# A change to a kernel

A Trainium2 kernel in raw Bass. Each change is traced through the code before it is run; then its result is given, and at the end why.

## The inputs

From the reference program:

~~~python
kernel_name = 'mk_gnn_preln_d2_gnn_r8_03b80a'
~~~

The reference program's inputs, by name, type and shape:

~~~text
x: float32 [6250, 256]
src: int32 [200000]
dst: int32 [200000]
edge_attr_16: float32 [200000, 16]
edge_type_8: int32 [200000]
L0_gnn_W1: float32 [256, 256]
L0_gnn_b1: float32 [256]
L0_gnn_W2: float32 [256, 256]
L0_gnn_b2: float32 [256]
L0_gnn_eps: float32 [1]
L1_gnn_weight: float32 [8, 256, 256]
L1_gnn_h_bias: float32 [256]
L1_gnn_loop_weight: float32 [256, 256]
~~~

## The kernel

This version passes the check below. Parts that the changes do not touch are left out, as marked.

~~~python
import concourse.bass as bass
from concourse import mybir
from contextlib import ExitStack
F32 = mybir.dt.float32
I32 = mybir.dt.int32
ALU = mybir.AluOpType
ACT = mybir.ActivationFunctionType
AX = mybir.AxisListType
def later(n, least):
    return not isinstance(n, int) or n >= least
def gnn_program(nc, x, src, dst, edge_type, W1, b1, W2, b2, eps, Wrel, rel_bias, Wloop, out):
    N, D = x.shape
    E, = src.shape
    R = Wrel.shape[0]
    P = 128
    C = D // P
    KT = 8
    GE = KT * P
    NG = -(-E // GE)
    TAIL = E - (NG - 1) * GE
    TAIL_P = TAIL // KT
    NB = 2
    GB = NG // NB
    SLOTS = 4
# ... lines 25 to 38 stand in the diff
    NCH = R * D // 512
    RC = 512 // D
    assert NG == NB * GB and NG == SLOTS * ROUNDS and TAIL % KT == 0 and (NT - 1) % (2 * ST) == 0
    assert NOWHERE > N + W and NCH == 4 and C == 2
    h0_rows = nc.dram_tensor("h0_rows", (N, D), F32, kind="Internal").ap()
    msg_rows = nc.dram_tensor("msg_rows", (N, R * D), F32, kind="Internal").ap()
    msg_table = msg_rows.rearrange("n (r d) -> (n r) d", r=R)
    rest_rows = nc.dram_tensor("rest_rows", (N, D), F32, kind="Internal").ap()
    with ExitStack() as ctx:
        def sb(name, shape, dt=F32):
            return ctx.enter_context(nc.sbuf_tensor(name, shape, dt))
        def sem(name):
            return ctx.enter_context(nc.semaphore(name))
        sums = sb("sums", [P, C, ACC])
        rows = sb("rows", [P, SLOTS, KT, D])
# ... lines 54 to 59 stand in the diff
        base_i = sb("base_i", [P, NG], I32)
        check = sb("check", [P, 4])
        in_windows = sb("in_windows", [P, 1], I32)
        iota_i = sb("iota_i", [P, W], I32)
        iota_w = sb("iota_w", [P, W])
        window = sb("window", [P, W])
        part_i = sb("part_i", [P, 1], I32)
        part_f = sb("part_f", [P, 1])
        ident = sb("ident", [P, P])
        first = sb("first", [P, P])
        w1 = sb("w1", [P, C, D])
        w2 = sb("w2", [P, C, D])
        wrel = sb("wrel", [P, C, R, D])
        wloop = sb("wloop", [P, C, D])
        b1_c = sb("b1_c", [P, C])
        b2_r = sb("b2_r", [P, D])
        bias_r = sb("bias_r", [P, D])
        eps1 = sb("eps1", [P, 1])
        lneps = sb("lneps", [P, 1])
        xin = sb("xin", [P, 2, ST, D])
        h_out = sb("h_out", [P, 2, ST, D])
        stats = sb("stats", [P, 2, ST, 6])
        meanvar = sb("meanvar", [P, 2, ST, 2])
# ... lines 83 to 98 stand in the diff
        s_lists = sem("s_lists")
        s_float = sem("s_float")
        s_const = sem("s_const")
        s_iota = sem("s_iota")
        s_ident = sem("s_ident")
        s_weights = sem("s_weights")
        s_eps_in = sem("s_eps_in")
        s_eps = sem("s_eps")
        s_listT = sem("s_listT")
        s_listC = sem("s_listC")
# ... lines 109 to 111 left out
        s_viol = sem("s_viol")
        s_max = sem("s_max")
        s_maxT = sem("s_maxT")
        s_flag = sem("s_flag")
        s_xin = [sem(f"s_xin{n}") for n in range(2)]
# ... lines 117 to 122 left out
        s_h0t = sem("s_h0t")
        s_self = sem("s_self")
        s_h0st = [sem(f"s_h0st{n}") for n in range(2)]
        s_free = [sem(f"s_free{n}") for n in range(SLOTS)]
        s_idx = [sem(f"s_idx{n}") for n in range(SLOTS)]
        s_rows = [sem(f"s_rows{n}") for n in range(SLOTS)]
        s_onehot = sem("s_onehot")
        s_group = sem("s_group")
# ... lines 131 to 140 stand in the diff
        s_x1b = sem("s_x1b")
        s_stats3 = sem("s_stats3")
        s_mv3 = sem("s_mv3")
        s_std3 = sem("s_std3")
        s_rstd3 = sem("s_rstd3")
        s_shift3 = sem("s_shift3")
        s_h1 = sem("s_h1")
        s_h1tp = sem("s_h1tp")
        s_h1t = sem("s_h1t")
        s_msg = [sem(f"s_msg{n}") for n in range(NCH)]
# ... lines 151 to 163 stand in the diff
        def set_of(rows_ap, n):
            return rows_ap[bass.ds(n * ST * P, ST * P), :].rearrange(set_rows, p=P)
        @block.sync
        def _(sp):
            for n in range(2):
                sp.dma_start(xin[:, n], set_of(x, n)).then_inc(s_xin[n], 16)
            for to, of in ((eps1[:], eps.partition_broadcast(P)), (b2_r[:], b2.partition_broadcast(P)),
                           (bias_r[:], rel_bias.partition_broadcast(P)),
                           (w1[:], W1.rearrange("(k p) d -> p k d", p=P)),
# ... lines 173 to 176 left out
                sp.dma_start(to, of).then_inc(s_weights, 16)
            sp.dma_start(b1_c[:], b1.rearrange("(o p) -> p o", p=P), allow_slow_non_contiguous=True
                         ).then_inc(s_weights, 16)
            sp.wait_ge(s_pad, 1)
            for raw, flat in ((src_raw, src), (type_raw, edge_type), (dst_raw, dst)):
                g = 0
                for b, m in ((0, GB), (1, GB - 2), (1, 1)):
                    p0 = g - GB * b
                    sp.dma_start(raw[p0:p0 + m, b, :],
                                 flat[g * GE:(g + m) * GE].rearrange("(g e) -> g e", e=GE)).then_inc(s_lists, 16)
                    g += m
                sp.dma_start(raw[GB - 1:GB, 1, 0:TAIL],
                             flat[(NG - 1) * GE:E].rearrange("(g e) -> g e", g=1)).then_inc(s_lists, 16)
            def h0_set(i, n, s, tiles, then):
                sp.wait_ge(s_h0, n + 1)
# ... lines 192 to 255 stand in the diff
            nc.gpsimd.iota(part_i[:], pattern=[[0, 1]], base=0, channel_multiplier=1).then_inc(s_const, 1)
            nc.gpsimd.memset(src_raw, 0)
            nc.gpsimd.memset(type_raw, 0)
            nc.gpsimd.memset(dst_raw, NOWHERE).then_inc(s_pad, 1)
# ... lines 260 to 264 left out
            nc.gpsimd.tensor_scalar(to_msg_f, src_f, float(R), None, ALU.mult).then_inc(s_float, 1)
            pool.wait_ge(s_float, 3)
            nc.gpsimd.tensor_tensor(to_msg_f, to_msg_f, type_f, ALU.add).then_inc(s_float, 1)
            pool.wait_ge(s_float, 4)
            nc.gpsimd.tensor_copy(dst_f, dst_raw).then_inc(s_float, 1)
# ... lines 270 to 289 stand in the diff
            def h0_set(i, n, s, tiles):
                act.wait_ge(s_mv, n + 1)
                nc.scalar.activation(std[:, s, 0:tiles], meanvar[:, s, 0:tiles, 1], ACT.Sqrt,
                                     bias=lneps[:]).then_inc(s_std, 1)
                act.wait_ge(s_shift, n + 1)
                if later(n, 2):
                    act.wait_ge(s_h0t, n - 1)
                    act.wait_ge(s_h0st[s], 16 * i)
                for t in range(tiles):
                    last = nc.scalar.activation(h_out[:, s, t], xin[:, s, t], ACT.Relu,
                                                bias=shift[:, s, t:t + 1], scale=rstd[:, s, t:t + 1])
                last.then_inc(s_h0, 1)
# ... lines 302 to 304 left out
            with act.Fori(1, PAIRS) as i:
                for s in range(2):
                    h0_set(i, 2 * i + s, s, ST)
            h0_set(PAIRS, SETS, 0, 1)
            for n in range(3 * NB * 2):
                a, b, h = n // (NB * 2), n // 2 % NB, n % 2
                act.wait_ge(s_listT, n + 1)
                to = idx_all[:, a] if a < 2 else dst_all[:]
# ... lines 313 to 388 stand in the diff
                dve.wait_ge(s_xin[s], 16 * (i + 1))
                for t in range(tiles):
                    last = nc.vector.bn_stats(stats[:, s, t], xin[:, s, t])
                last.then_inc(s_stats, 1)
                dve.wait_ge(s_stats, n + 1)
                dve.sem_inc(s_pass["dve"], 1)
                for t in range(tiles):
                    last = nc.vector.bn_aggr(meanvar[:, s, t], stats[:, s, t])
                last.then_inc(s_mv, 1)
            def stage_norm(n, s, tiles):
                dve.wait_ge(s_std, n + 1)
                nc.vector.reciprocal(rstd[:, s, 0:tiles], std[:, s, 0:tiles]).then_inc(s_rstd, 1)
                dve.wait_ge(s_rstd, n + 1)
                nc.vector.scalar_tensor_tensor(out=shift[:, s, 0:tiles], in0=meanvar[:, s, 0:tiles, 0],
                                               scalar=-1.0, in1=rstd[:, s, 0:tiles],
                                               op0=ALU.mult, op1=ALU.mult).then_inc(s_shift, 1)
            def stage_self(n, s, tiles):
                at = n * (ST * P) if tiles == ST else LAST
                dve.wait_ge(s_h0t, n + 1)
                for c in range(C):
                    last = nc.vector.tensor_scalar(sums[:, c, bass.ds(at, tiles * P)],
                                                   bank[2 * s + c][:, 0:tiles * P], eps1[:], None, ALU.mult)
# ... lines 411 to 416 stand in the diff
            nc.vector.tensor_copy(iota_w[:], iota_i[:])
            nc.vector.tensor_copy(part_f[:], part_i[:]).then_inc(s_iota, 1)
            dve.wait_ge(s_iota, 2)
            nc.vector.memset(first[0:1, :], 1.0)
            nc.vector.tensor_scalar(ident[:], iota_w[:], part_f[:], None, ALU.is_equal).then_inc(s_ident, 1)
            dve.wait_ge(s_weights, 16 * NCONST)
# ... lines 423 to 440 left out
            nc.vector.tensor_copy(base_i[:], bank[0][:, 0:NG]).then_inc(s_base_c, 1)
            dve.wait_ge(s_base_c, 1)
            nc.vector.tensor_tensor(local[:, 0:NG], dst_all[:], base_f[:].unsqueeze(2).broadcast_to([P, NG, KT]),
                                    ALU.subtract).then_inc(s_local, 1)
            dve.wait_ge(s_local, 1)
            mid = onehot[:, 0:2].rearrange("p q k w -> p (q k w)")[:, 0:NG * KT].rearrange("p (g k) -> p g k", k=KT)
            nc.vector.tensor_scalar(mid, local[:, 0:NG], -(W - 1) / 2, None, ALU.add).then_inc(s_viol, 1)
            dve.wait_ge(s_viol, 1)
            nc.vector.tensor_reduce(check[:, 0:1], mid[:, 0:NG - 1], axis=AX.XY, op=ALU.max,
                                    apply_absolute_value=True)
            nc.vector.tensor_reduce(check[0:TAIL_P, 2:3], mid[0:TAIL_P, NG - 1], axis=AX.X, op=ALU.max,
# ... lines 452 to 463 stand in the diff
                    onehot[:, q], nodes.unsqueeze(1).broadcast_to([P, KT, W]),
                    dests.rearrange("p g k -> p (g k)").unsqueeze(2).broadcast_to([P, KT, W]), ALU.is_equal)
# ... lines 466 to 472 stand in the diff
                    with dve.Fori(0, ROUNDS) as i:
# ... lines 474 to 484 stand in the diff
                    with dve.Fori(0, ROUNDS) as i:
                        for b in range(SLOTS):
                            g = SLOTS * i + b
                            nc.vector.tensor_scalar(window[:], iota_w[:], -float(W), None, ALU.add
                                                    ).then_inc(s_window, 1)
                            with dve.Fori(0, NT) as w:
                                n = g * NT + w
                                dve.wait_ge(s_window, n + g + (layer * NG * (NT + 1) + 1))
                                nc.vector.tensor_scalar(window[:], window[:], float(W), None, ALU.add
                                                        ).then_inc(s_window, 1)
                                dve.wait_ge(s_window, n + g + (layer * NG * (NT + 1) + 2))
                                one_hots(0, window[:], dst_all[:, bass.ds(g, 1), :]).then_inc(s_onehot, 1)
                                dve.wait_ge(s_group, n + (done + 1))
                                dve.wait_ge(s_added, n + (done + FREE_BANKS))
                                add(0, w * W).then_inc(s_added, 1)
# ... lines 500 to 577 stand in the diff
                pe.sem_inc(s_free[b], 1)
            pe.wait_ge(s_ident, 1)
            def turn_h0(n, s, tiles):
                pe.wait_ge(s_h0, n + 1)
                if later(n, 2):
                    pe.wait_ge(s_self, n - 1)
                for t in range(tiles):
                    for c in range(C):
                        last = nc.tensor.transpose(bank[2 * s + c][:, t * P:(t + 1) * P],
                                                   h_out[:, s, t, c * P:(c + 1) * P], ident[:])
                last.then_inc(s_h0t, 1)
# ... lines 589 to 595 left out
            for flat, ready in ((src_f, 1), (to_msg_f, 4), (dst_f, 5)):
                pe.wait_ge(s_float, ready)
                for b in range(NB):
                    for h in range(2):
                        if n >= 4:
                            pe.wait_ge(s_listC, n - 3)
                        for k in range(4):
                            last = nc.tensor.transpose(bank[4 + n % 4][:, k * GB:(k + 1) * GB],
                                                       flat[0:GB, b, 4 * h + k:GE:KT], ident[0:GB, 0:GB])
                        last.then_inc(s_listT, 1)
                        n += 1
            pe.wait_ge(s_listC, n)
            pe.wait_ge(s_self, SETS + 1)
            nc.tensor.matmul(bank[0][:, 0:NG], first[:], dst_all[:, :, 0], start=True, stop=True
                             ).then_inc(s_base, 1)
# ... lines 611 to 617 stand in the diff
                    for c in range(C):
# ... lines 619 to 634 stand in the diff
                        for b in range(SLOTS):
                            g = SLOTS * i + b
                            with pe.Fori(0, NT) as w:
                                pe.wait_ge(s_rows[b], 16 * KT * i + 16 * KT * (layer * ROUNDS + 1))
# ... lines 639 to 720 stand in the diff
    import numpy as _np
    import concourse.bacc as _bacc
    from concourse import mybir as _mybir
# ... lines 724 to 734 left out
~~~

## The check

Each version is built for the chip and then run in the instruction-level simulator with its race detector on. The run must end, and the outputs must be finite and agree with the reference within bounds. A version can fail by a data race, a semaphore race, a deadlock, NaN or inf, wrong values, a read of memory that it has not written, or a refusal by the build. The simulator fills memory that was never written with NaN and refuses most reads of bytes that still belong to an earlier tile.

## Change 1, to the kernel above

~~~diff
--- before.py
+++ after.py
@@ -25,14 +25,18 @@
     ROUNDS = NG // SLOTS
     W = P
     NT = -(-N // P)
-    LAST = N - P
-    OVER = (NT - 1) * P - LAST
+    LAST = (NT - 1) * P
+    LEFT = N - LAST
+    SPLIT = LEFT // 16 * 16
+    EARLY = NT - 3
     ACC = N + W
     ST = 4
     SETS = (NT - 1) // ST
     PAIRS = SETS // 2
     FREE_BANKS = 2
     NCONST = 9
+    PLAN = 6
+    MSG_BANK = (5, 6, 7, 5)
     NOWHERE = 1 << 14
     HALF = 0.5 ** 0.5
     LN_EPS = 1e-5
@@ -54,6 +58,14 @@
         onehot = sb("onehot", [P, 2, KT, W])
         idx_all = sb("idx_all", [P, 2, NG, KT], I32)
         idx = sb("idx", [P, SLOTS, KT], I32)
+        ready = sb("ready", [1, NG])
+        ready_i = sb("ready_i", [1, NG], I32)
+        done_f = sb("done_f", [1, NG + 1])
+        tile_i = sb("tile_i", [1, NG + 1], I32)
+        turn_i = sb("turn_i", [1, NG], I32)
+        ones = sb("ones", [1, NG])
+        steps_back = sb("steps_back", [P, NG])
+        zeros = sb("zeros", [P, C, P])
         dst_all = sb("dst_all", [P, NG, KT])
         local = sb("local", [P, NG + 1, KT])
         base_f = sb("base_f", [P, NG])
@@ -83,16 +95,22 @@
         std = sb("std", [P, 2, ST])
         rstd = sb("rstd", [P, 2, ST])
         shift = sb("shift", [P, 2, ST])
-        hidden = sb("hidden", [P, 2, C, P])
-        x1 = sb("x1", [P, 2, D])
-        h1t = sb("h1t", [P, 2, C, P])
-        msg = sb("msg", [P, 2, R * D])
+        hidden = sb("hidden", [P, C, P])
+        x1 = sb("x1", [P, D])
+        h1t = sb("h1t", [P, C, P])
+        msg = sb("msg", [P, R * D])
+        turned = sb("turned", [P, C, P])
+        x_in = sb("x_in", [P, D])
+        x_b2 = sb("x_b2", [P, D])
+        x1_bias = sb("x1_bias", [P, D])
+        rest = sb("rest", [P, D])
+        h1 = sb("h1", [P, D])
+        out_sb = sb("out_sb", [P, D])
         room = [rows[:, n].rearrange("p k (b f) -> p (k b f)", b=1) for n in range(SLOTS)]
         def as_blocks(ap):
             return ap.rearrange("p (b e) -> p b e", b=NB)
         src_raw, type_raw, dst_raw = (as_blocks(room[n].bitcast(I32)) for n in (0, 1, 2))
         src_f, type_f, to_msg_f, dst_f = (as_blocks(room[n]) for n in (3, 0, 1, 0))
-        final = msg[:, :, 0:C * ST * P].rearrange("p s (c n) -> p s c n", c=C)
         psum = ctx.enter_context(nc.psum_tensor("psum", [P, 8, 512], F32))
         bank = [psum[:, n] for n in range(8)]
         s_pad = sem("s_pad")
@@ -131,10 +149,11 @@
         s_added = sem("s_added")
         s_window = sem("s_window")
         s_sums = sem("s_sums")
-        s_zero = sem("s_zero")
-        s_x3 = [sem(f"s_x3{n}") for n in range(2)]
+        s_plan = sem("s_plan")
+        s_x = sem("s_x")
         s_y1 = sem("s_y1")
         s_hid = sem("s_hid")
+        s_zero = sem("s_zero")
         s_y2 = sem("s_y2")
         s_xb = sem("s_xb")
         s_x1 = sem("s_x1")
@@ -151,13 +170,13 @@
         s_msgc = [sem(f"s_msgc{n}") for n in range(NCH)]
         s_loop = sem("s_loop")
         s_rest = sem("s_rest")
-        s_msgst = [sem(f"s_msgst{n}") for n in range(2)]
-        s_restst = [sem(f"s_restst{n}") for n in range(2)]
-        s_rin = [sem(f"s_rin{n}") for n in range(2)]
+        s_msgst = sem("s_msgst")
+        s_restst = sem("s_restst")
+        s_rin = sem("s_rin")
         s_fin = sem("s_fin")
         s_fint = sem("s_fint")
         s_out = sem("s_out")
-        s_outst = [sem(f"s_outst{n}") for n in range(2)]
+        s_outst = sem("s_outst")
         s_pass = {e: sem(f"s_pass_{e}") for e in ("pool", "act", "dve")}
         set_rows = "(t p) d -> p t d"
         block = ctx.enter_context(nc.Block())
@@ -192,64 +211,28 @@
                 if tiles == ST:
                     sp.dma_start(set_of(h0_rows, n), h_out[:, s]).then_inc(s_h0st[s], 16)
                 else:
-                    sp.dma_start(h0_rows[LAST + OVER:N, :], h_out[OVER:P, s, 0]).then_inc(s_h0st[s], 16)
+                    for a, z in ((0, SPLIT), (SPLIT, LEFT)):
+                        sp.dma_start(h0_rows[LAST + a:LAST + z, :], h_out[a:z, s, 0]).then_inc(s_h0st[s], 16)
                 if then == ST:
                     sp.dma_start(xin[:, s], set_of(x, n + 2)).then_inc(s_xin[s], 16)
                 elif then:
-                    sp.dma_start(xin[:, s, 0], x[LAST:N, :]).then_inc(s_xin[s], 16)
+                    sp.dma_start(xin[0:LEFT, s, 0], x[LAST:N, :]).then_inc(s_xin[s], 16)
             with sp.Fori(0, PAIRS - 1) as i:
                 for s in range(2):
                     h0_set(i, 2 * i + s, s, ST, ST)
             h0_set(PAIRS - 1, SETS - 2, 0, ST, 1)
             h0_set(PAIRS - 1, SETS - 1, 1, ST, 0)
             h0_set(PAIRS, SETS, 0, 1, 0)
-            def tile_x(j, s, at):
-                sp.dma_start(xin[:, s, 0], x[at:at + P, :] if isinstance(at, int) else x[bass.ds(at, P), :]
-                             ).then_inc(s_x3[s], 16)
-            def tile_out(j, s, at, skip=0):
-                here = (lambda a: a[at + skip:at + P, :]) if isinstance(at, int) else (
-                    lambda a: a[bass.ds(at, P), :])
-                for n in range(NCH):
-                    sp.wait_ge(s_msgc[n], j + 1)
-                sp.dma_start(here(msg_rows), msg[skip:P, s]).then_inc(s_msgst[s], 16)
-                sp.wait_ge(s_rest, j + 1)
-                sp.dma_start(here(rest_rows), xin[skip:P, s, 3]).then_inc(s_restst[s], 16)
-            sp.wait_ge(s_h0t, SETS + 1)
-            tile_x(0, 0, 0)
-            sp.wait_ge(s_xb, 1)
-            tile_x(1, 1, P)
-            with sp.Fori(0, (NT - 3) // 2) as i:
-                for s in range(2):
-                    sp.wait_ge(s_xb, 2 * i + s + 2)
-                    tile_x(2 * i + s + 2, s, (2 * i + s + 2) * P)
-                    tile_out(2 * i + s, s, (2 * i + s) * P)
-            sp.wait_ge(s_xb, NT - 1)
-            tile_x(NT - 1, 0, LAST)
-            tile_out(NT - 3, 0, (NT - 3) * P)
-            tile_out(NT - 2, 1, (NT - 2) * P)
-            tile_out(NT - 1, 0, LAST, OVER)
-            def out_set(n, s, tiles, then):
-                sp.wait_ge(s_out, n + 1)
-                if tiles == ST:
-                    sp.dma_start(set_of(out, n), h_out[:, s]).then_inc(s_outst[s], 16)
-                else:
-                    sp.dma_start(out[LAST + OVER:N, :], h_out[OVER:P, s, 0]).then_inc(s_outst[s], 16)
-                if then == ST:
-                    sp.dma_start(xin[:, s], set_of(rest_rows, n + 2)).then_inc(s_rin[s], 16)
-                elif then:
-                    sp.dma_start(xin[:, s, 0], rest_rows[LAST:N, :]).then_inc(s_rin[s], 16)
-            sp.wait_ge(s_restst[0], 16 * (NT + 1) // 2)
-            sp.wait_ge(s_restst[1], 16 * (NT // 2))
-            for n in range(2):
-                sp.dma_start(xin[:, n], set_of(rest_rows, n)).then_inc(s_rin[n], 16)
-            with sp.Fori(0, PAIRS - 1) as i:
-                for s in range(2):
-                    out_set(2 * i + s, s, ST, ST)
-            out_set(SETS - 2, 0, ST, 1)
-            out_set(SETS - 1, 1, ST, 0)
-            out_set(SETS, 0, 1, 0)
-            sp.wait_ge(s_outst[0], 16 * (PAIRS + 1))
-            sp.wait_ge(s_outst[1], 16 * PAIRS)
+            def feed(layer):
+                with sp.Fori(0, ROUNDS) as i:
+                    for b in range(SLOTS):
+                        sp.wait_ge(s_free[b], i + (layer * ROUNDS + 1))
+                        sp.dma_start(idx[:, b], idx_all[:, layer, bass.ds(SLOTS * i + b, 1), :].rearrange(
+                            "p g k -> p (g k)")).then_inc(s_idx[b], 16)
+            sp.wait_ge(s_listC, 4)
+            feed(0)
+            sp.wait_ge(s_listC, 8)
+            feed(1)
         @block.gpsimd
         def _(pool):
             nc.gpsimd.iota(iota_i[:], pattern=[[1, W]], base=0, channel_multiplier=0)
@@ -270,20 +253,18 @@
             def gather(layer, table):
                 with pool.Fori(0, ROUNDS) as i:
                     for b in range(SLOTS):
-                        pool.wait_ge(s_idx[b], i + (layer * ROUNDS + 1))
+                        pool.wait_ge(s_idx[b], 16 * i + 16 * (layer * ROUNDS + 1))
                         pool.sem_inc(s_pass["pool"], 1)
                         for k in range(KT):
                             pool.indirect_dma_start(
                                 out=rows[:, b, k], out_offset=None, in_=table,
                                 in_offset=bass.IndirectOffsetOnAxis(ap=idx[:, b, k:k + 1], axis=0),
                             ).then_inc(s_rows[b], 16)
-            pool.wait_ge(s_h0st[0], 16 * (PAIRS + 1))
+            pool.wait_ge(s_h0st[0], 16 * (PAIRS + 2))
             pool.wait_ge(s_h0st[1], 16 * PAIRS)
+            pool.wait_ge(s_listT, 12)
             gather(0, h0_rows)
-            pool.wait_ge(s_y1, NT)
-            nc.gpsimd.memset(sums[:], 0.0).then_inc(s_zero, 1)
-            pool.wait_ge(s_msgst[0], 16 * (NT + 1) // 2)
-            pool.wait_ge(s_msgst[1], 16 * (NT // 2))
+            pool.wait_ge(s_msgst, 16 * (NT + 1))
             gather(1, msg_table)
         @block.scalar
         def _(act):
@@ -313,76 +294,76 @@
                 nc.scalar.copy(to[:, b * GB:(b + 1) * GB, 4 * h:4 * h + 4].rearrange("p g k -> p k g"),
                                bank[4 + n % 4][:, 0:4 * GB].rearrange("p (k g) -> p k g", k=4)
                                ).then_inc(s_listC, 1)
-            act.wait_ge(s_listC, 12)
-            def feed(layer):
+            act.wait_ge(s_weights, 16 * NCONST)
+            act.wait_ge(s_plan, PLAN)
+            early = act.value_load(tile_i[0:1, NG:NG + 1], min_val=0, max_val=EARLY)
+            act.dma_start(x_in[:], x[0:P, :]).then_inc(s_x, 16)
+            def load(to, rows_ap, j, count):
+                if isinstance(j, int) and j == NT - 1:
+                    act.dma_start(to[0:LEFT], rows_ap[LAST:N, :]).then_inc(count, 16)
+                elif not isinstance(j, int) or j < NT:
+                    act.dma_start(to[:], rows_ap[bass.ds(j * P, P), :]).then_inc(count, 16)
+            def store(rows_ap, j, of, count):
+                if isinstance(j, int) and j == NT - 1:
+                    for a, z in ((0, SPLIT), (SPLIT, LEFT)):
+                        act.dma_start(rows_ap[LAST + a:LAST + z, :], of[a:z]).then_inc(count, 16)
+                else:
+                    act.dma_start(rows_ap[bass.ds(j * P, P), :], of[:]).then_inc(count, 16)
+            def messages(j, n):
+                act.wait_ge(s_msg[n], j + 1)
+                nc.scalar.copy(msg[:, 512 * n:512 * (n + 1)], bank[MSG_BANK[n]]).then_inc(s_msgc[n], 1)
+            def dense(j, g, done):
+                act.wait_ge(s_y1, j + 1)
+                for o in range(C):
+                    last = nc.scalar.activation(hidden[:, o], bank[4][:, o * P:(o + 1) * P], ACT.Relu,
+                                                bias=b1_c[:, o:o + 1])
+                last.then_inc(s_hid, 1)
+                nc.scalar.copy(sums[:, :, bass.ds(j * P, P)], zeros[:]).then_inc(s_zero, 1)
+                act.wait_ge(s_mv3, j + 1)
+                nc.scalar.activation(std[:, 0, 0:1], meanvar[:, 0, 0, 1:2], ACT.Sqrt,
+                                     bias=lneps[:]).then_inc(s_std3, 1)
+                act.wait_ge(s_xb, j + 1)
+                load(x_in, x, j + 1, s_x)
+                act.wait_ge(s_shift3, j + 1)
+                nc.scalar.activation(h1[:], x1[:], ACT.Relu, bias=shift[:, 0, 0:1], scale=rstd[:, 0, 0:1]
+                                     ).then_inc(s_h1, 1)
+                act.wait_ge(s_h1tp, j + 1)
+                nc.scalar.copy(h1t[:], bank[4][:, 0:C * P].rearrange("p (c n) -> p c n", c=C)
+                               ).then_inc(s_h1t, 1)
+                act.wait_ge(s_msgst, 16 * j)
+                messages(j, 0)
+                messages(j, 2)
+                for n in range(NCH):
+                    act.wait_ge(s_msgc[n], j + 1)
+                store(msg_rows, j, msg, s_msgst)
+                act.wait_ge(s_rest, j + 1)
+                store(rest_rows, j, rest, s_restst)
+            def finish(j, g, done):
+                if g is not None:
+                    act.wait_ge(s_added, g + (done + FREE_BANKS))
+                act.sem_inc(s_pass["act"], 1)
+                nc.scalar.copy(turned[:], sums[:, :, bass.ds(j * P, P)]).then_inc(s_fin, 1)
+                act.wait_ge(s_out, j + 1)
+                store(out, j, out_sb, s_outst)
+                load(rest, rest_rows, j + 1, s_rin)
+            def tiles(layer, work):
                 with act.Fori(0, ROUNDS) as i:
                     for b in range(SLOTS):
-                        act.wait_ge(s_free[b], i + (layer * ROUNDS + 1))
-                        act.sem_inc(s_pass["act"], 1)
-                        nc.scalar.copy(idx[:, b], idx_all[:, layer, bass.ds(SLOTS * i + b, 1), :].rearrange(
-                            "p g k -> p (g k)")).then_inc(s_idx[b], 1)
-            feed(0)
-            act.wait_ge(s_weights, 16 * NCONST)
-            def front(j, s):
-                act.wait_ge(s_y1, j + 1)
-                if later(j, 2):
-                    act.wait_ge(s_y2, j - 1)
-                for o in range(C):
-                    last = nc.scalar.activation(hidden[:, s, o], bank[4][:, o * P:(o + 1) * P], ACT.Relu,
-                                                bias=b1_c[:, o:o + 1])
-                last.then_inc(s_hid, 1)
-            def norm(j, s):
-                act.wait_ge(s_mv3, j + 1)
-                nc.scalar.activation(std[:, s, 0:1], meanvar[:, s, 0, 1:2], ACT.Sqrt,
-                                     bias=lneps[:]).then_inc(s_std3, 1)
-                act.wait_ge(s_shift3, j + 1)
-                if later(j, 2):
-                    act.wait_ge(s_h1tp, j - 1)
-                nc.scalar.activation(h_out[:, s, 0], x1[:, s], ACT.Relu,
-                                     bias=shift[:, s, 0:1], scale=rstd[:, s, 0:1]).then_inc(s_h1, 1)
-            def turned(j, s):
-                act.wait_ge(s_h1tp, j + 1)
-                if later(j, 2):
-                    act.wait_ge(s_loop, j - 1)
-                nc.scalar.copy(h1t[:, s], bank[6][:, 0:C * P].rearrange("p (c n) -> p c n", c=C)
-                               ).then_inc(s_h1t, 1)
-            def messages(j, s, r, n):
-                act.wait_ge(s_msg[n], j + 1)
-                if later(r, 1):
-                    act.wait_ge(s_msgst[s], 16 * r)
-                nc.scalar.copy(msg[:, s, 512 * n:512 * (n + 1)], bank[n][:]).then_inc(s_msgc[n], 1)
-            def step(i, j, s):
-                front(j, s)
-                if later(j, 1):
-                    messages(j - 1, 1 - s, i - 1 + s, 0)
-                norm(j, s)
-                if later(j, 1):
-                    messages(j - 1, 1 - s, i - 1 + s, 2)
-                turned(j, s)
-            for s in range(2):
-                step(0, s, s)
-            step(1, 2, 0)
-            step(1, 3, 1)
-            with act.Fori(2, NT // 2) as i:
-                for s in range(2):
-                    step(i, 2 * i + s, s)
-            step(NT // 2, NT - 1, 0)
-            messages(NT - 1, 0, NT // 2, 0)
-            messages(NT - 1, 0, NT // 2, 2)
-            feed(1)
-            def to_turn(n, s, tiles):
-                if later(n, 2):
-                    act.wait_ge(s_fint, n - 1)
-                    act.sem_inc(s_pass["act"], 1)
-                at = n * (ST * P) if tiles == ST else LAST
-                nc.scalar.copy(final[:, s, :, 0:tiles * P], sums[:, :, bass.ds(at, tiles * P)]).then_inc(s_fin, 1)
-            act.wait_ge(s_sums, 2)
-            for s in range(2):
-                to_turn(s, s, ST)
-            with act.Fori(1, PAIRS) as i:
-                for s in range(2):
-                    to_turn(2 * i + s, s, ST)
-            to_turn(SETS, 0, 1)
+                        g = SLOTS * i + b
+                        turn = act.value_load(turn_i[0:1, bass.ds(g, 1)], min_val=0, max_val=1)
+                        with act.If(turn == 1):
+                            j = act.value_load(tile_i[0:1, bass.ds(g, 1)], min_val=0, max_val=EARLY)
+                            work(j, g, layer * NG)
+                act.wait_ge(s_sums, layer + 1)
+                with act.Fori(early, NT - 2) as j:
+                    work(j, None, 0)
+                for j in (NT - 2, NT - 1):
+                    work(j, None, 0)
+            tiles(0, dense)
+            act.wait_ge(s_restst, 16 * (NT + 1))
+            load(rest, rest_rows, 0, s_rin)
+            tiles(1, finish)
+            act.wait_ge(s_outst, 16 * (NT + 1))
         @block.vector
         def _(dve):
             def stage_in(i, n, s, tiles):
@@ -411,6 +392,9 @@
                 last.then_inc(s_self, 1)
             nc.vector.memset(lneps[:], LN_EPS)
             nc.vector.memset(first[:], 0.0)
+            nc.vector.memset(zeros[:], 0.0)
+            nc.vector.memset(ones[:], 1.0)
+            nc.vector.memset(done_f[:], 0.0)
             nc.vector.memset(local[:, NG], -1.0)
             nc.vector.memset(sums[:, :, N:ACC], 0.0).then_inc(s_iota, 1)
             dve.wait_ge(s_const, 1)
@@ -452,12 +436,36 @@
                                     apply_absolute_value=True).then_inc(s_viol, 1)
             dve.wait_ge(s_viol, 2)
             nc.vector.tensor_tensor(check[0:TAIL_P, 0:1], check[0:TAIL_P, 0:1], check[0:TAIL_P, 2:3],
-                                    ALU.max).then_inc(s_max, 1)
+                                    ALU.max).then_inc(s_viol, 1)
+            nc.vector.tensor_tensor(steps_back[:, 0:NG - 1], base_f[:, 0:NG - 1], base_f[:, 1:NG],
+                                    ALU.subtract).then_inc(s_viol, 1)
+            dve.wait_ge(s_viol, 4)
+            nc.vector.tensor_reduce(check[:, 3:4], steps_back[:, 0:NG - 1], axis=AX.X, op=ALU.max
+                                    ).then_inc(s_viol, 1)
+            dve.wait_ge(s_viol, 5)
+            nc.vector.scalar_tensor_tensor(out=check[:, 0:1], in0=check[:, 3:4], scalar=float(W),
+                                           in1=check[:, 0:1], op0=ALU.mult, op1=ALU.max).then_inc(s_max, 1)
             dve.wait_ge(s_maxT, 1)
             nc.vector.tensor_reduce(check[0:1, 1:2], bank[1][0:1, 0:P], axis=AX.X, op=ALU.max).then_inc(s_max, 1)
             dve.wait_ge(s_max, 2)
             nc.vector.tensor_scalar(in_windows[0:1, :], check[0:1, 1:2], W / 2, None, ALU.is_lt).then_inc(s_flag, 1)
+            nc.vector.tensor_scalar(ready_i[:], base_i[0:1, :], W.bit_length() - 1, None, ALU.arith_shift_right
+                                    ).then_inc(s_plan, 1)
+            dve.wait_ge(s_plan, 1)
+            nc.vector.tensor_scalar(ready[:], ready_i[:], float(EARLY), None, ALU.min).then_inc(s_plan, 1)
+            dve.wait_ge(s_plan, 2)
             dve.wait_ge(s_flag, 1)
+            nc.vector.tensor_copy(check[0:1, 2:3], in_windows[0:1, :]).then_inc(s_plan, 1)
+            dve.wait_ge(s_plan, 3)
+            nc.vector.tensor_scalar(ready[:], ready[:], check[0:1, 2:3], None, ALU.mult).then_inc(s_plan, 1)
+            dve.wait_ge(s_plan, 4)
+            nc.vector.tensor_tensor_scan(out=done_f[:, 1:NG + 1], data0=ones[:], data1=ready[:], initial=0.0,
+                                         op0=ALU.add, op1=ALU.min).then_inc(s_plan, 1)
+            dve.wait_ge(s_plan, 5)
+            nc.vector.tensor_copy(tile_i[:], done_f[:])
+            nc.vector.tensor_tensor(turn_i[:], done_f[:, 1:NG + 1], done_f[:, 0:NG], ALU.subtract
+                                    ).then_inc(s_plan, 1)
+            dve.wait_ge(s_plan, PLAN)
             windowed = dve.value_load(in_windows[0:1, 0:1], min_val=0, max_val=1)
             def one_hots(q, nodes, dests):
                 return nc.vector.tensor_tensor(
@@ -466,7 +474,8 @@
             def add(q, at):
                 cols = sums[:, :, bass.ds(at, W)]
                 return nc.vector.tensor_tensor(cols, cols, psum[:, 2 * q:2 * q + C, 0:W], ALU.add)
-            def accumulate(layer):
+            early = dve.value_load(tile_i[0:1, NG:NG + 1], min_val=0, max_val=EARLY)
+            def accumulate(layer, before, after):
                 with dve.If(windowed == 1):
                     done = layer * NG
                     one_hots(0, iota_w[:], local[:, 0:1, :]).then_inc(s_onehot, 1)
@@ -474,11 +483,17 @@
                         for b in range(SLOTS):
                             g, q = SLOTS * i + b, b % 2
                             at = dve.value_load(base_i[0:1, bass.ds(g, 1)], min_val=0, max_val=N - 1)
+                            turn = dve.value_load(turn_i[0:1, bass.ds(g, 1)], min_val=0, max_val=1)
+                            j = dve.value_load(tile_i[0:1, bass.ds(g, 1)], min_val=0, max_val=EARLY)
                             one_hots(1 - q, iota_w[:], local[:, bass.ds(g + 1, 1), :]).then_inc(s_onehot, 1)
+                            with dve.If(turn == 1):
+                                before(j)
                             dve.wait_ge(s_group, g + (done + 1))
                             dve.sem_inc(s_free[b], 1)
                             dve.wait_ge(s_added, g + (done + FREE_BANKS))
                             add(q, at).then_inc(s_added, 1)
+                            with dve.If(turn == 1):
+                                after(j)
                     dve.wait_ge(s_added, done + NG + FREE_BANKS)
                 with dve.Else():
                     done = layer * NG * NT
@@ -500,78 +515,50 @@
                             dve.sem_inc(s_free[b], 1)
                     dve.wait_ge(s_added, done + NG * NT + FREE_BANKS)
                 dve.sem_inc(s_sums, 1)
+                with dve.Fori(early, NT) as j:
+                    before(j)
+                    after(j)
             dve.wait_ge(s_self, SETS + 1)
             dve.sem_inc(s_added, FREE_BANKS)
-            accumulate(0)
-            def front(i, j, s):
-                dve.wait_ge(s_x3[s], 16 * (i + 1))
-                nc.vector.tensor_tensor(xin[:, s, 1], xin[:, s, 0], b2_r[:], ALU.add).then_inc(s_xb, 1)
-            def normed(j, s):
+            def dense_before(j):
+                dve.wait_ge(s_x, 16 * j + 16)
+                nc.vector.tensor_tensor(x_b2[:], x_in[:], b2_r[:], ALU.add).then_inc(s_xb, 1)
                 dve.wait_ge(s_xb, j + 1)
                 dve.wait_ge(s_y2, j + 1)
-                nc.vector.tensor_tensor(x1[:, s], xin[:, s, 1], bank[5][:, 0:D], ALU.add).then_inc(s_x1, 1)
+                nc.vector.tensor_tensor(x1[:], x_b2[:], bank[4][:, C * P:C * P + D], ALU.add).then_inc(s_x1, 1)
                 dve.wait_ge(s_x1, j + 1)
-                nc.vector.bn_stats(stats[:, s, 0], x1[:, s]).then_inc(s_stats3, 1)
+                nc.vector.bn_stats(stats[:, 0, 0], x1[:]).then_inc(s_stats3, 1)
                 dve.wait_ge(s_stats3, j + 1)
                 dve.sem_inc(s_pass["dve"], 1)
-                nc.vector.bn_aggr(meanvar[:, s, 0], stats[:, s, 0]).then_inc(s_mv3, 1)
+                nc.vector.bn_aggr(meanvar[:, 0, 0], stats[:, 0, 0]).then_inc(s_mv3, 1)
                 dve.wait_ge(s_std3, j + 1)
-                nc.vector.reciprocal(rstd[:, s, 0:1], std[:, s, 0:1]).then_inc(s_rstd3, 1)
+                nc.vector.reciprocal(rstd[:, 0, 0:1], std[:, 0, 0:1]).then_inc(s_rstd3, 1)
                 dve.wait_ge(s_rstd3, j + 1)
-                nc.vector.scalar_tensor_tensor(out=shift[:, s, 0:1], in0=meanvar[:, s, 0, 0:1], scalar=-1.0,
-                                               in1=rstd[:, s, 0:1], op0=ALU.mult, op1=ALU.mult
+                nc.vector.scalar_tensor_tensor(out=shift[:, 0, 0:1], in0=meanvar[:, 0, 0, 0:1], scalar=-1.0,
+                                               in1=rstd[:, 0, 0:1], op0=ALU.mult, op1=ALU.mult
                                                ).then_inc(s_shift3, 1)
-            def messages(j, s, r, n):
+                nc.vector.tensor_tensor(x1_bias[:], x1[:], bias_r[:], ALU.add).then_inc(s_x1b, 1)
+            def messages(j, n):
                 dve.wait_ge(s_msg[n], j + 1)
-                if later(r, 1):
-                    dve.wait_ge(s_msgst[s], 16 * r)
-                nc.vector.tensor_copy(msg[:, s, 512 * n:512 * (n + 1)], bank[n]).then_inc(s_msgc[n], 1)
-            def rest(j, s, r):
-                nc.vector.tensor_tensor(xin[:, s, 2], x1[:, s], bias_r[:], ALU.add).then_inc(s_x1b, 1)
+                nc.vector.tensor_copy(msg[:, 512 * n:512 * (n + 1)], bank[MSG_BANK[n]]).then_inc(s_msgc[n], 1)
+            def dense_after(j):
+                dve.wait_ge(s_msgst, 16 * j)
+                messages(j, 1)
                 dve.wait_ge(s_x1b, j + 1)
+                dve.wait_ge(s_restst, 16 * j)
                 dve.wait_ge(s_loop, j + 1)
-                if later(r, 1):
-                    dve.wait_ge(s_restst[s], 16 * r)
-                nc.vector.scalar_tensor_tensor(out=xin[:, s, 3], in0=bank[7][:, 0:D], scalar=HALF,
-                                               in1=xin[:, s, 2], op0=ALU.mult, op1=ALU.add).then_inc(s_rest, 1)
-            def step(i, j, s):
-                front(i, j, s)
-                if later(j, 1):
-                    messages(j - 1, 1 - s, i - 1 + s, 1)
-                normed(j, s)
-                if later(j, 1):
-                    messages(j - 1, 1 - s, i - 1 + s, 3)
-                    rest(j - 1, 1 - s, i - 1 + s)
-            for i in range(2):
-                for s in range(2):
-                    step(i, 2 * i + s, s)
-            with dve.Fori(2, NT // 2) as i:
-                for s in range(2):
-                    step(i, 2 * i + s, s)
-            step(NT // 2, NT - 1, 0)
-            messages(NT - 1, 0, NT // 2, 1)
-            messages(NT - 1, 0, NT // 2, 3)
-            rest(NT - 1, 0, NT // 2)
-            dve.wait_ge(s_zero, 1)
-            accumulate(1)
-            def finish(i, n, s, tiles):
-                dve.wait_ge(s_rin[s], 16 * (i + 1))
-                if later(i, 1):
-                    dve.wait_ge(s_outst[s], 16 * i)
-                dve.wait_ge(s_fint, n + 1)
-                for h in range(0, tiles, 2):
-                    m = min(2, tiles - h)
-                    last = nc.vector.scalar_tensor_tensor(
-                        out=h_out[:, s, h:h + m].rearrange("p t d -> p (t d)"),
-                        in0=bank[2 * s + h // 2][:, 0:m * D], scalar=HALF,
-                        in1=xin[:, s, h:h + m].rearrange("p t d -> p (t d)"), op0=ALU.mult, op1=ALU.add)
-                last.then_inc(s_out, 1)
-            for s in range(2):
-                finish(0, s, s, ST)
-            with dve.Fori(1, PAIRS) as i:
-                for s in range(2):
-                    finish(i, 2 * i + s, s, ST)
-            finish(PAIRS, SETS, 0, 1)
+                nc.vector.scalar_tensor_tensor(out=rest[:], in0=bank[4][:, C * P:C * P + D], scalar=HALF,
+                                               in1=x1_bias[:], op0=ALU.mult, op1=ALU.add).then_inc(s_rest, 1)
+                messages(j, 3)
+            accumulate(0, dense_before, dense_after)
+            def finish(j):
+                dve.wait_ge(s_rin, 16 * j + 16)
+                dve.wait_ge(s_outst, 16 * j)
+                dve.wait_ge(s_fint, j + 1)
+                nc.vector.scalar_tensor_tensor(out=out_sb[:], in0=bank[5][:, 0:D], scalar=HALF,
+                                               in1=rest[:], op0=ALU.mult, op1=ALU.add).then_inc(s_out, 1)
+            dve.wait_ge(s_zero, NT)
+            accumulate(1, lambda j: None, finish)
         @block.tensor
         def _(pe):
             for b in range(SLOTS):
@@ -611,7 +598,7 @@
             pe.wait_ge(s_max, 1)
             nc.tensor.matmul(bank[1][0:1, 0:P], check[:, 0:1], ident[:], start=True, stop=True
                              ).then_inc(s_maxT, 1)
-            pe.wait_ge(s_flag, 1)
+            pe.wait_ge(s_plan, PLAN)
             windowed = pe.value_load(in_windows[0:1, 0:1], min_val=0, max_val=1)
             def window_sums(b, q):
                 for k in range(KT):
@@ -619,16 +606,24 @@
                         last = nc.tensor.matmul(bank[2 * q + c][:, 0:W], rows[:, b, k, c * P:(c + 1) * P],
                                                 onehot[:, q, k], start=k == 0, stop=k == KT - 1)
                 return last
-            def accumulate(layer):
+            early = pe.value_load(tile_i[0:1, NG:NG + 1], min_val=0, max_val=EARLY)
+            def accumulate(layer, before, after):
                 with pe.If(windowed == 1):
                     done = layer * NG
                     with pe.Fori(0, ROUNDS) as i:
                         for b in range(SLOTS):
                             g = SLOTS * i + b
+                            turn = pe.value_load(turn_i[0:1, bass.ds(g, 1)], min_val=0, max_val=1)
+                            j = pe.value_load(tile_i[0:1, bass.ds(g, 1)], min_val=0, max_val=EARLY)
+                            with pe.If(turn == 1):
+                                pe.wait_ge(s_added, g + (done + FREE_BANKS))
+                                before(j)
                             pe.wait_ge(s_rows[b], 16 * KT * i + 16 * KT * (layer * ROUNDS + 1))
                             pe.wait_ge(s_onehot, g + (layer * (NG + 1) + 1))
                             pe.wait_ge(s_added, g + (done + 1))
                             window_sums(b, b % 2).then_inc(s_group, 1)
+                            with pe.If(turn == 1):
+                                after(j)
                 with pe.Else():
                     done = layer * NG * NT
                     with pe.Fori(0, ROUNDS) as i:
@@ -639,82 +634,53 @@
                                 pe.wait_ge(s_onehot, g * NT + w + (done + 1))
                                 pe.wait_ge(s_added, g * NT + w + (done + FREE_BANKS))
                                 window_sums(b, 0).then_inc(s_group, 1)
-            accumulate(0)
-            pe.wait_ge(s_sums, 1)
+                pe.wait_ge(s_sums, layer + 1)
+                with pe.Fori(early, NT) as j:
+                    before(j)
+                    after(j)
             pe.wait_ge(s_weights, 16 * NCONST)
-            def messages(j, s, n):
-                if later(j, 1):
-                    pe.wait_ge(s_msgc[n], j)
+            def dense_before(j):
+                for o in range(C):
+                    for k in range(C):
+                        last = nc.tensor.matmul(bank[4][:, o * P:(o + 1) * P], w1[:, k, o * P:(o + 1) * P],
+                                                sums[:, k, bass.ds(j * P, P)], start=k == 0, stop=k == C - 1)
+                last.then_inc(s_y1, 1)
+                pe.wait_ge(s_rest, j)
+                pe.wait_ge(s_hid, j + 1)
                 for k in range(C):
-                    last = nc.tensor.matmul(bank[n], h1t[:, s, k],
+                    last = nc.tensor.matmul(bank[4][:, C * P:C * P + D], hidden[:, k], w2[:, k],
+                                            start=k == 0, stop=k == C - 1)
+                last.then_inc(s_y2, 1)
+            def messages(j, n):
+                for k in range(C):
+                    last = nc.tensor.matmul(bank[MSG_BANK[n]], h1t[:, k],
                                             wrel[:, k, RC * n:RC * (n + 1)].rearrange("p r d -> p (r d)"),
                                             start=k == 0, stop=k == C - 1)
                 last.then_inc(s_msg[n], 1)
-            def loop(j, s):
-                if later(j, 1):
-                    pe.wait_ge(s_rest, j)
+            def dense_after(j):
+                pe.wait_ge(s_h1, j + 1)
+                for c in range(C):
+                    last = nc.tensor.transpose(bank[4][:, c * P:(c + 1) * P], h1[:, c * P:(c + 1) * P], ident[:])
+                last.then_inc(s_h1tp, 1)
+                pe.wait_ge(s_h1t, j + 1)
+                for n, before in ((0, 3), (1, 1), (2, 2)):
+                    pe.wait_ge(s_msgc[before], j)
+                    messages(j, n)
                 for k in range(C):
-                    last = nc.tensor.matmul(bank[7][:, 0:D], h1t[:, s, k], wloop[:, k],
+                    last = nc.tensor.matmul(bank[4][:, C * P:C * P + D], h1t[:, k], wloop[:, k],
                                             start=k == 0, stop=k == C - 1)
                 last.then_inc(s_loop, 1)
-            def back(j, s):
-                for n in (2, 3):
-                    messages(j, s, n)
-                loop(j, s)
-            def step(j, s, at):
-                if later(j, 1):
-                    pe.wait_ge(s_hid, j)
-                for o in range(C):
-                    for k in range(C):
-                        last = nc.tensor.matmul(bank[4][:, o * P:(o + 1) * P], w1[:, k, o * P:(o + 1) * P],
-                                                sums[:, k, bass.ds(at, P)], start=k == 0, stop=k == C - 1)
-                last.then_inc(s_y1, 1)
-                if later(j, 1):
-                    pe.wait_ge(s_h1t, j)
-                    for n in (0, 1):
-                        messages(j - 1, 1 - s, n)
-                pe.wait_ge(s_hid, j + 1)
-                if later(j, 1):
-                    pe.wait_ge(s_x1, j)
-                for k in range(C):
-                    last = nc.tensor.matmul(bank[5][:, 0:D], hidden[:, s, k], w2[:, k],
-                                            start=k == 0, stop=k == C - 1)
-                last.then_inc(s_y2, 1)
-                if later(j, 1):
-                    back(j - 1, 1 - s)
-                pe.wait_ge(s_h1, j + 1)
+                pe.wait_ge(s_msgc[0], j + 1)
+                messages(j, 3)
+            accumulate(0, dense_before, dense_after)
+            def finish(j):
+                pe.wait_ge(s_fin, j + 1)
+                pe.wait_ge(s_out, j)
                 for c in range(C):
-                    last = nc.tensor.transpose(bank[6][:, c * P:(c + 1) * P], h_out[:, s, 0, c * P:(c + 1) * P],
-                                               ident[:])
-                last.then_inc(s_h1tp, 1)
-            for j in range(4):
-                step(j, j % 2, j * P)
-            with pe.Fori(2, NT // 2) as i:
-                for s in range(2):
-                    step(2 * i + s, s, (2 * i + s) * P)
-            step(NT - 1, 0, LAST)
-            pe.wait_ge(s_h1t, NT)
-            for n in (0, 1):
-                messages(NT - 1, 0, n)
-            back(NT - 1, 0)
-            for n in range(NCH):
-                pe.wait_ge(s_msgc[n], NT)
-            accumulate(1)
-            def turn_sums(n, s, tiles):
-                pe.wait_ge(s_fin, n + 1)
-                if later(n, 2):
-                    pe.wait_ge(s_out, n - 1)
-                for t in range(tiles):
-                    for c in range(C):
-                        last = nc.tensor.transpose(bank[2 * s + t // 2][:, (t % 2 * C + c) * P:][:, 0:P],
-                                                   final[:, s, c, t * P:(t + 1) * P], ident[:])
+                    last = nc.tensor.transpose(bank[5][:, c * P:(c + 1) * P], turned[:, c], ident[:])
                 last.then_inc(s_fint, 1)
-            for s in range(2):
-                turn_sums(s, s, ST)
-            with pe.Fori(1, PAIRS) as i:
-                for s in range(2):
-                    turn_sums(2 * i + s, s, ST)
-            turn_sums(SETS, 0, 1)
+            pe.wait_ge(s_msgc[3], NT)
+            accumulate(1, lambda j: None, finish)
 _INS = ['x', 'src', 'dst', 'edge_type_8', 'L0_gnn_W1', 'L0_gnn_b1', 'L0_gnn_W2', 'L0_gnn_b2', 'L0_gnn_eps',
         'L1_gnn_weight', 'L1_gnn_h_bias', 'L1_gnn_loop_weight']
 def kernel(**inputs):
~~~

### Trace

1. The diff in order.
 - Constants: `LAST` becomes `(NT - 1) * P`; `LEFT`, `SPLIT`, `EARLY`, `PLAN = 6` and `MSG_BANK = (5, 6, 7, 5)` are new.
 - Buffers: plan rows (`ready`, `done_f`, `tile_i`, `turn_i`, `ones`, `steps_back`), `zeros`, and single-buffered `hidden`, `x1`, `h1t`, `msg`, `x_in`, `rest`, `out_sb`; `final` is gone.
 - Semaphores: `s_plan` and `s_x` are new; `s_msgst`, `s_restst`, `s_rin` and `s_outst` become single.
 - SP: the last tile is split, the tile traffic is gone, and `feed` now issues DMAs.
 - Pool: waits on `s_idx` scale by 16, `s_listT` is awaited, and the memset is gone.
 - ACT: `dense`, `finish` and `tiles` are added, with loads and stores.
 - DVE: plan arithmetic, and `accumulate` with `before`/`after`.
 - PE: the same split, with dense results in bank 4 and messages in banks 5, 6 and 7.

2. The plan. `data0=ones, data1=ready, op0=ALU.add, op1=ALU.min` gives done[g+1] = min(done[g] + 1, ready[g]). With ready = 0,0,1,3,3 the result is 0,0,0,1,2,3, and the turns are 0,0,1,1,1. Could a turn be negative? `check` takes the maximum with W times the largest backward step of the base, so a decrease of 1 gives 128, which fails `is_lt` W/2. Then `ready` is multiplied by 0. Turns stay in {0,1}. The increments of `s_plan` are ready_i, min, flag copy, product, scan and turn: 6 = `PLAN`. `done_f[0]` is written by the memset.

3. Is a tile final when taken? A turn at g needs (j+1)*128 <= base[g]. PE waits `s_added` >= g + done + 2, meaning groups 0..g-1 are added, and later windows start at or above base[g]. ACT zeroes tile j only after `s_y1` j+1. DVE adds at that time touch higher columns. Closed. In layer 1 `finish` waits on `g + (done + FREE_BANKS)` with done = NG, which matches 2 + NG increments from layer 0. `s_zero` reaches NT before layer 1 adds.

4. The last tile. `xin[0:LEFT, s, 0]` leaves the upper partitions with an earlier set's finite data. These turn into columns from N on, inside ACC. Only LEFT rows are stored. `x_in` and `rest` likewise were fully written by earlier tiles. The split stores give `s_h0st[0]` PAIRS + 2 DMAs, and `s_msgst` and `s_restst` NT + 1; the waits name those totals. No early wait is satisfied by a mixture, because each earlier wait asks for everything issued so far.

5. Index feeding. SP waits `s_listC` 4 (layer 0 copies) and 8 (layer 1 copies). A second DMA into `idx[:, b]` waits on `s_free[b]`, incremented after `s_group`, which follows all eight gathers. Pool waits 16*i + 16. The gathers overwrite `rows`, which alias the raw lists; `pool.wait_ge(s_listT, 12)` puts the last PE read first. Closed.

6. Deadlock in a turn at group g. DVE issues the next one-hot, then waits `s_y2`. PE needs `s_added` for g-1 (done), `s_rest` j (DVE's previous `after`) and `s_hid` (ACT). ACT then needs `s_mv3` and `s_shift3` from DVE, both before its `s_group` wait. PE does `window_sums`, DVE adds, then both run `after`. Messages need `s_msgc[3]` j for n=0, `s_msgc[1]` j, `s_msgc[2]` j, then `s_msgc[0]` j+1 for n=3. ACT copies 0 then 2, DVE copies 1 then rest then 3. For j=0 the first three waits are zero; for a middle j the previous tile supplies them. At j=NT-1 the load of j+1 is skipped. In layer 1, `finish` waits `s_fin`, `s_fint` and `s_out` in a chain with no cycle. Closed.

7. Single buffers. `hidden` is rewritten after `s_y1` j+1, which follows y2 of j on PE, where matmuls complete in order. `h1t` is rewritten after `s_h1tp` j+1, behind every message matmul of tile j. `msg` waits on `s_msgst` 16*j in both writers. `x_in` is reloaded after `s_xb`. `x1` is rewritten after `s_y2` j+1, behind the h1 transposes. `rest` waits on `s_restst`, and `turned` on `s_out`. Bytes are ordered.

8. PSUM by bank. Bank 5 holds messages 0 and 3; n=3 waits `s_msgc[0]` j+1, and n=0 of the next tile waits `s_msgc[3]`. Banks 6 and 7 wait on their own copies. Layer 1's bank 5 waits `s_msgc[3]` NT, then `s_out` j. Those close.

9. Bank 4 holds y1 or transposes in columns 0:256, and y2 or the loop product in 256:512. Within a tile, y2 waits `s_hid`; the transposes wait `s_h1`, after DVE's x1 read; loop follows `s_h1t`. Across tiles, is DVE's read for `rest` of tile j-1 ended before the y1 matmuls of tile j? In `dense_before` on PE the matmuls into `bank[4][:, o * P:(o + 1) * P]` come first, and `pe.wait_ge(s_rest, j)` stands only after `last.then_inc(s_y1, 1)`.

10. Follow the tail loop, `before(j); after(j)`, for j=1. After loop(0), PE waits `s_msgc[0]` >= 1, an ACT copy, then issues messages(0,3) and y1(1). DVE reads `bank[4][:, C * P:C * P + D]` after `s_loop` >= 1 and increments `s_rest` at its end. Neither `s_msgc[0]` nor `s_msg` depends on that read. The windowed path adds `s_added`, but with turns at g-1 and g, DVE's add of g-1 precedes its `after(j-1)`, so it does not help. ACT's read of y1(1) in bank 4 can likewise meet DVE's read for tile 0.

11. The bytes are disjoint, and the loop values survive the flag clearing of y1's `start=True`. The Trainium skill's PSUM page, however, says that two engines on one bank and 32-partition quadrant collide even on disjoint columns, reads against reads included, and that guarding is per bank. By its timing, message 3 usually separates y1 from the read, so a real overlap is possible, not certain; only an order-based detector reports it every time.

12. Other points. The plan's shift has int32 input and output with an integral amount. The dynamic loops reach j at most NT-3, so `ds(j * P, P)` stays within N. DMA never touches PSUM. The growth in space is small.

13. Ranking. Values, counts and cycles close. The one fault left is the unordered bank 4 access: PE y1 of tile j (and ACT's hidden read) against DVE's `rest` read of tile j-1, in layer 0. The earlier code kept y1 and loop in banks 4 and 7. The forecast is a PSUM bank conflict, with the doubt resting on whether the detector works by bank and by order.

Verdict before the run: it fails with a data race (chance of passing: 42 in 100).

### Result

The version failed with a data race.

~~~text
PsumBankConflict: PSUM bank conflict (core 0): DVE READ(psum) and the earlier PE WRITE(psum) both use PSUM bank 4, partitions 0-31, and nothing orders them: the earlier instruction is PE instruction #4134 and engine DVE is only synchronized with PE instructions through #4128.
Prior Instruction I-3375 :  PE Matmult out=[dt.float32@psum_set+2176:[[4096, 128], [1, 128]]] in=[dt.float32@sums_set:R[PE_tmp_3371][[12756, 128], [1, 128]], dt.float32@w1_set+384:[[512, 128], [1, 128]]] start_tensor_calc=False stop_tensor_calc=True tile_size=(128, 128) tile_position=(0, 0)  update:S[s_y1]++1
Current Instruction I-2105 : DVE TensorScalarPtr wait:S[s_loop]>=R[DVE_tmp_2084] out=[dt.float32@rest_set:[[256, 128], [1, 256]]] in=[dt.float32@psum_set+2304:[[4096, 128], [1, 256]], 0.7071067811865476, dt.float32@x1_bias_set:[[256, 128], [1, 256]]] op0=AluOpType.mult reverse0=False op1=AluOpType.add reverse1=False apply_transpose=False is_tensor_scalar_addr=False is_scalar_tensor_tensor=True is_tensor_tensor_scan=False negate_second_output=False  update:S[s_rest]++1
~~~

## Trying a fix

Steps 9 and 10 found this. PE #4134, with `s_y1` and output at 2176, is the last y1 matmul; the DVE read at 2304 is tile j-1's loop product. #4128 ends the loop. A repair must put `s_rest` >= j before y1.

~~~diff
--- before.py
+++ after.py
@@ -641,4 +641,5 @@
             pe.wait_ge(s_weights, 16 * NCONST)
             def dense_before(j):
+                pe.wait_ge(s_rest, j)
                 for o in range(C):
                     for k in range(C):
@@ -646,5 +647,4 @@
                                                 sums[:, k, bass.ds(j * P, P)], start=k == 0, stop=k == C - 1)
                 last.then_inc(s_y1, 1)
-                pe.wait_ge(s_rest, j)
                 pe.wait_ge(s_hid, j + 1)
                 for k in range(C):
~~~

The wait puts all of y1 after the DVE read for tile j-1, and ACT's hidden read follows through `s_y1`; y2 stays covered by PE order. That `s_rest` increment needs only message 1 and the loop product of tile j-1, older stores and earlier DVE work, so no cycle appears, and tile 0 waits for zero. No count or space changes. The remaining risk is a fault in layer 1 or the dynamic DMAs that the first stop hid. Chance of passing: 82 in 100.

The patched version passed the check.

The pass confirms that `pe.wait_ge(s_rest, j)` above the y1 matmuls removes the conflict and leaves no cycle or other fault that the check finds; the patched version was not run on a chip. The patch cures the fault and adds no wait, since it only moves one. The try's "must" is too strong: keeping the two products in separate banks, as before the change, with the waits that each bank needs, would also keep this pair apart. It gives up y1 of tile j running beside the DVE read for tile j-1; both hunks form one move, tested together.

## Why change 1 failed

The deciding rule is per bank and partitions, not per column: two engines may use the same partitions of one bank only when something orders them. The message states it, and the Trainium skill's PSUM page gives the same rule for the chip. In the kernel before the change, y1 was in `bank[4]` and the loop product in `bank[7]`, so this pair never shared a bank.

A chip could be harmed if the accesses overlap in time (not run): the PSUM page reports error 1004 and wrong data for such a collision. Message 3 stands between the loop product and y1 on PE, but it does not order y1 after DVE's read.

The trace in hindsight. Steps 9 and 10 decided it: the y1 matmuls precede the `s_rest` wait, and DVE's read is covered neither by `s_msgc[0]` nor, where two turns are at adjacent groups, by the windowed `s_added`; the tail loop has no `s_added` wait. Five statements are false. Two are in step 7, each one tile off: `s_y1` j+1 follows y2 of tile j-1, not of j, and `s_h1tp` j+1 follows the message matmuls of tile j-1, not of j. Those are the last readers of the old `hidden` and `h1t`, so both buffers are safe all the same. The last sentence of step 10, and step 13 where it adds "and ACT's hidden read", miss `act.wait_ge(s_rest, j + 1)` in `dense`: ACT passes it for tile 0 before it reads y1 of tile 1, so that pair was ordered in the failing version too. Step 12 says that the dynamic loops reach j at most NT-3; that holds for ACT's loop, but `pe.Fori(early, NT)` and `dve.Fori(early, NT)` reach NT-1, and there PE's `sums` columns run up to NT*P, which stays inside ACC. The result settles the doubt left in steps 11 and 13: the checker judges by bank and by order, not by bytes or likely timing. "message 3 usually separates y1 from the read" in step 11 was an estimate, and no run shows it. The pass of the patched version agrees with the orders, counts and cycles closed in steps 2 to 8, in the simulator only.

To carry over. When a change packs products that had separate PSUM banks into one bank, check, within an iteration and across the loop's back edge, that something orders every two accesses by different engines to the same partitions of that bank, two reads included, even where the columns are disjoint.
